# A change to a kernel

A Trainium2 kernel in raw Bass. Each change is traced through the code before it is run; then its result is given, and at the end why.

## The inputs

The reference program's inputs, by name, type and shape:

~~~text
x: float32 [4, 256, 256]
ctx_2048: float32 [4, 512, 256]
mask_Bx1xSxS2_ff0: float32 [4, 1, 256, 512]
mask_BxS2_bf1: bool [4, 512]
mask_BxS2_ik0: int32 [4, 512]
L0_xattn_ln1_scale: float32 [256]
L0_xattn_ln1_offset: float32 [256]
L0_xattn_wq1: float32 [256, 2048]
L0_xattn_bq1: float32 [2048]
L0_xattn_wk1: float32 [256, 2048]
L0_xattn_bk1: float32 [2048]
L0_xattn_wv1: float32 [256, 2048]
L0_xattn_bv1: float32 [2048]
L0_xattn_wo1: float32 [2048, 256]
L0_xattn_bo1: float32 [256]
L0_xattn_bias_k1: float32 [1, 1, 16, 128]
L0_xattn_bias_v1: float32 [1, 1, 16, 128]
L0_xattn_ln2_scale: float32 [256]
L0_xattn_ln2_offset: float32 [256]
L0_xattn_wq2: float32 [256, 2048]
L0_xattn_bq2: float32 [2048]
L0_xattn_wk2: float32 [256, 2048]
L0_xattn_bk2: float32 [2048]
L0_xattn_wv2: float32 [256, 2048]
L0_xattn_bv2: float32 [2048]
L0_xattn_wo2: float32 [2048, 256]
L0_xattn_bo2: float32 [256]
L0_xattn_bias_k2: float32 [1, 1, 16, 128]
L0_xattn_bias_v2: float32 [1, 1, 16, 128]
L0_xattn_ln_mlp_scale: float32 [256]
L0_xattn_ln_mlp_offset: float32 [256]
L0_xattn_w_fc1: float32 [256, 1024]
L0_xattn_b_fc1: float32 [1024]
L0_xattn_w_fc2: float32 [1024, 256]
L0_xattn_b_fc2: float32 [256]
L1_xattn_Wq: float32 [256, 256]
L1_xattn_bq: float32 [256]
L1_xattn_Wk: float32 [256, 64]
L1_xattn_bk: float32 [64]
L1_xattn_Wv: float32 [256, 64]
L1_xattn_bv: float32 [64]
L1_xattn_Wo: float32 [256, 256]
L1_xattn_bo: float32 [256]
L1_xattn_gamma: float32 [256]
L1_xattn_beta: float32 [256]
L2_xattn_Wq: float32 [256, 256]
L2_xattn_Wk: float32 [256, 256]
L2_xattn_Wv: float32 [256, 256]
L2_xattn_Wo: float32 [256, 256]
L2_xattn_ln_gamma: float32 [256]
L2_xattn_ln_beta: float32 [256]
L2_xattn_gate: float32 [1]
L3_xattn_q_w: float32 [256, 256]
L3_xattn_q_b: float32 [256]
L3_xattn_kv_w: float32 [256, 512]
L3_xattn_kv_b: float32 [512]
L3_xattn_out_w: float32 [256, 256]
L3_xattn_out_b: float32 [256]
L3_xattn_postnorm_w: float32 [256]
L3_xattn_mlp_w1: float32 [256, 1024]
L3_xattn_mlp_b1: float32 [1024]
L3_xattn_mlp_w2: float32 [1024, 256]
L3_xattn_mlp_b2: float32 [256]
~~~

## The kernel

This version passes the check below. Parts that the changes do not touch are left out, as marked.

~~~python
import numpy as np
import concourse.bass as bass
from concourse import mybir
from contextlib import ExitStack
FP32 = mybir.dt.float32
FP32R = mybir.dt.float32r
INT32 = mybir.dt.int32
UINT8 = mybir.dt.uint8
ALU = mybir.AluOpType
ACT = mybir.ActivationFunctionType
AX = mybir.AxisListType
P = 128
B, Q, S, D = 4, 256, 512, 256
# ... lines 14 to 16 left out
KD = D // P
QT = Q // P
# ... lines 19 to 55 left out
class Shared:
    def __init__(self, nc, ctx):
        sb = lambda n, s, d=FP32: ctx.enter_context(nc.sbuf_tensor(n, s, d))
# ... lines 59 to 62 left out
        self.bank = [ctx.enter_context(nc.psum_tensor(f"bank{i}", [P, 2, 512], FP32)) for i in range(4)]
# ... lines 64 to 128 left out
def attention0(nc, sh, packs, ln_cols, u_init, wq_dram, lk_dram, bq_lk_dram, passes=2, pairs=NP0):
# ... lines 130 to 141 left out
    with ExitStack() as ctx:
        sb = lambda n, s, d=FP32: ctx.enter_context(nc.sbuf_tensor(n, s, d))
# ... lines 144 to 186 left out
        t_bank = lambda g: sh.one(3 + g % 2)
# ... lines 188 to 226 left out
        def _(pool):
# ... lines 228 to 259 left out
            with pool.Fori(0, passes) as a:
                with pool.Fori(0, pairs) as hp:
# ... lines 262 to 265 left out
                    for g in range(N0):
                        b, hh, qt = g // 4, g // 2 % 2, g % 2
# ... lines 268 to 304 left out
        def _(pe):
# ... lines 306 to 357 left out
            def scores(it, g):
                b, hh, qt = g // 4, g // 2 % 2, g % 2
# ... lines 360 to 434 left out
        def _(act):
# ... lines 436 to 456 left out
            def exp(it, g):
# ... lines 458 to 463 left out
                b, hh, qt = g // 4, g // 2 % 2, g % 2
                act.activation(learned_e[:, at], lk_pair[:, b * QT + qt, hh:hh + 1], ACT.Exp, bias=neg_max[:, at],
                               scale=-1.0).then_inc(learned_e_ready, 1)
            def pt_high_part(it, g):
# ... lines 468 to 472 left out
                act.activation(pt_hi[:, u % 2, :, g % 2 * P:(g % 2 + 1) * P],
                               t_bank(g).rearrange("p (s q) -> p s q", s=ST), ACT.Copy).then_inc(pt_high, 1)
# ... lines 475 to 520 left out
        def _(dve):
# ... lines 522 to 553 left out
            def tile_max(it, g):
                b, hh, qt = g // 4, g // 2 % 2, g % 2
# ... lines 556 to 655 left out
        self.name, self.NH, self.HD, self.KVH, self.SK, self.scale = name, heads, hd, kv_heads, keys, scale
# ... lines 657 to 663 left out
        self.KT = keys // P
        self.parts = 1 if keys <= 512 else 2
        self.PW = keys // self.parts
# ... lines 667 to 681 left out
        last = 2 * self.UQ - 1
# ... lines 683 to 696 left out
ROWS = 65
MASKED = 1e30
def small_attention(nc, sh, L, k_src, weights, cols_dram, rows_dram, mask_dram, gate_dram, dest):
    HD, UQ, GT, KH, SK, KT, PW = L.HD, L.UQ, L.GT, L.KH, L.SK, L.KT, L.PW
# ... lines 701 to 709 left out
    with ExitStack() as ctx:
        sb = lambda n, s, d=FP32: ctx.enter_context(nc.sbuf_tensor(L.name + n, s, d))
# ... lines 712 to 719 left out
        q_full = sb("q_full", [P, KD, Q])
        q_part = [sb(f"q_{n}", [P, KD, Q], FP32R) for n in ("hi", "lo")]
        k_part = [sb(f"k_{n}", [P, L.KK, SK], FP32R) for n in ("hi", "lo")]
        q_stack = [sb(f"q_stack{i}", [ROWS, 4, Q], FP32R) for i in range(2)]
        k_stack = [sb(f"k_stack{i}", [ROWS, KH, SK], FP32R) for i in range(2)]
        values = sb("values", [P, KT, L.KVH, 32])
        pt = sb("pt", [P, 2, 4, KT, P])
        probs = sb("probs", [P, L.NPB, SK])
        if key_mask:
            zeros = sb("zeros", [P, 1, 1])
            mask_raw = sb("mask_raw", [B, S], mask_dram.dtype)
            mask_bias = sb("mask_bias", [B, S])
# ... lines 732 to 735 left out
        av_sb = sb("av_sb", [P, P])
        inv = sb("inv", [P, 4])
        attn, result = (w_raw[:, i, 0:QT * D].rearrange("p (t d) -> p t d", t=QT) for i in range(2))
        attn_hi, attn_lo = sb("attn_hi", [P, KD, Q], FP32R), sb("attn_lo", [P, KD, Q], FP32R)
        q_rows = nc.dram_tensor(L.name + "_q_rows", (B, 2, D, Q), FP32).ap()
        k_rows = nc.dram_tensor(L.name + "_k_rows", (B, 2, L.KF, SK), FP32).ap()
        names = ("queries_stored keys_stored0 keys_stored1 weights_loaded small_loaded x_loaded src_loaded mask_loaded mask_copied mask_row_steps setup_done "
                 "w_high w_split cols_ready gate_ready chunk_done chunk_high chunk_used q_full_ready q_high "
                 "scores_ready max_ready exp_ready turned pt_copied_dve pt_copied_act mix_done mix_used "
                 "attn_high inv_ready result_ready stack_loaded0 stack_loaded1 waits_taken_dve waits_taken_sp")
        (queries_stored, keys_stored0, keys_stored1, weights_loaded, small_loaded, x_loaded, src_loaded, mask_loaded, mask_copied, mask_row_steps, setup_done,
         w_high, w_split, cols_ready, gate_ready, chunk_done, chunk_high, chunk_used, q_full_ready, q_high,
         scores_ready, max_ready, exp_ready, turned, pt_copied_dve, pt_copied_act, mix_done, mix_used,
         attn_high, inv_ready, result_ready, stack_loaded0, stack_loaded1, waits_taken_dve, waits_taken_sp) = map(sem, names.split())
        stack_loaded = (stack_loaded0, stack_loaded1)
# ... lines 751 to 767 left out
        def _(sp):
            def load_src(b):
                sp.dma_start(x_b[:], sh.xs[:, bass.ds(b * QT, QT), :]).then_inc(x_loaded, 16)
# ... lines 771 to 780 left out
            def store_keys(b, kk):
                sp.wait_ge(chunk_used, L.chunk_count(b - 1, ("k", (kk, L.parts - 1))))
                for n in range(2):
                    sp.dma_start(k_rows[bass.ds(b, 1), n, kk * L.KP:(kk + 1) * L.KP].rearrange("o p q -> (o p) q"),
                                 k_part[n][0:L.KP, kk, :].bitcast(FP32)).then_inc(keys_stored[kk], 16)
            def query_stack(b, qd):
                if qd == 0:
                    sp.wait_ge(queries_stored, (b + 1) * 32)
                for r in range(3):
                    sp.dma_start(q_stack[qd % 2][r * HD:(r + 1) * HD, :, :].bitcast(FP32),
                                 q_rows[bass.ds(b, 1), int(r == 2), qd * 4 * HD:(qd + 1) * 4 * HD, :]
                                 .rearrange("o (h d) q -> d (o h) q", d=HD)).then_inc(stack_loaded[qd % 2], 16)
            def key_stack(b, qd):
# ... lines 794 to 797 left out
                for r in range(3):
                    sp.dma_start(k_stack[qd % 2][r * HD:(r + 1) * HD, :, :].bitcast(FP32),
                                 k_rows[bass.ds(b, 1), int(r == 1), qd * KH * HD:(qd + 1) * KH * HD, :]
                                 .rearrange("o (h d) q -> d (o h) q", d=HD)).then_inc(stack_loaded[qd % 2], 16)
                if key_mask:
                    sp.dma_start(k_stack[qd % 2][ROWS - 1:ROWS, :, 0:S].bitcast(FP32),
                                 mask_row[:, bass.ds(b, 1), :].broadcast_to([1, KH, S])).then_inc(stack_loaded[qd % 2], 16)
# ... lines 805 to 825 left out
            if key_mask:
                sp.dma_start(mask_raw[:], mask_dram).then_inc(mask_loaded, 16)
                sp.wait_ge(mask_row_steps, 1)
                sp.dma_start(mask_row[:], mask_bias[:]).then_inc(mask_loaded, 16)
# ... lines 830 to 832 left out
            sp.wait_ge(setup_done, STACKS_SET)
# ... lines 834 to 844 left out
        def _(pool):
            for i in range(2):
                pool.memset(q_stack[i][:].bitcast(FP32), 0.0).then_inc(setup_done, 1)
                pool.memset(k_stack[i][:].bitcast(FP32), 0.0).then_inc(setup_done, 1)
            pool.wait_ge(setup_done, 4)
            if key_mask:
                for i in range(2):
                    pool.memset(q_stack[i][ROWS - 1:ROWS, :, :].bitcast(FP32), 1.0).then_inc(setup_done, 1)
            else:
                pool.nop().then_inc(setup_done, 2)
            pool.wait_ge(setup_done, STACKS_SET)
            pool.memset(values[:], 0.0).then_inc(setup_done, 1)
            pool.wait_ge(setup_done, STACKS_SET + 1)
            pool.memset(values[:, :, :, HD:HD + 1], 1.0).then_inc(setup_done, 1)
            pool.wait_ge(setup_done, STACKS_SET + 2)
            if key_mask:
                pool.memset(zeros[:], 0.0).then_inc(setup_done, 1)
            else:
                pool.nop().then_inc(setup_done, 1)
        @block.tensor
        def _(pe):
            def chunk(it, x, start=False):
# ... lines 867 to 884 left out
                elif kind == "k":
                    kk, part = c
# ... lines 887 to 900 left out
            def scores(it, g):
                qd, qt, h = g // 8, g // 4 % 2, g % 4
                if g % 8 == 0:
                    pe.wait_ge(stack_loaded[qd % 2], stack_count(it, qd))
# ... lines 905 to 974 left out
        def _(act):
            def chunk(it, x, start=False):
# ... lines 977 to 988 left out
                elif kind == "k":
                    kk, part = c
                    if not start:
                        act.wait_ge(keys_stored[kk], (it + 1) * 32)
                    act.activation(k_part[0][0:L.KP, kk, part * PW:(part + 1) * PW], c_bank[0:L.KP, 0:PW],
                                   ACT.Identity, bias=cols[0:L.KP, 2 + kk:3 + kk]).then_inc(chunk_high, 1)
# ... lines 995 to 1002 left out
            def pt_part(it, g):
                for c in range(L.parts):
                    m = part_of(g, c)
                    if m % 2 == 1:
                        act.wait_ge(turned, TURN.after(it, m))
                        act.wait_ge(mix_done, pt_free(it, g))
                        act.activation(pt[:, g // 4 % 2, g % 4, c * TP:(c + 1) * TP, :],
                                       sh.one(4 + m % 2)[:, 0:PW].rearrange("p (s q) -> p s q", s=TP), ACT.Copy)\
                           .then_inc(pt_copied_act, 1)
            def mix(it, x):
                kind, j = x
                if kind == "av":
                    act.wait_ge(mix_done, MIX.after(it, L.n_mix[x]))
                    act.activation(av_sb[:], m_bank[:, 0:P], ACT.Copy).then_inc(mix_used, 1)
                elif kind == "turn":
                    act.wait_ge(mix_done, MIX.after(it, L.n_mix[x]))
                    act.activation(attn_hi[:], m_bank.rearrange("p (k q) -> p k q", k=KD), ACT.Copy).then_inc(attn_high, 1)
            def round_of(it, first=False, last=False):
                for g in range(GT):
# ... lines 1022 to 1025 left out
                    elif not last:
# ... lines 1027 to 1040 left out
            for k in range(KD):
                for n in range(2):
                    part = slice(n * (L.W // 2), (n + 1) * (L.W // 2))
# ... lines 1044 to 1058 left out
        def _(dve):
            def chunk(it, x, start=False):
# ... lines 1061 to 1067 left out
                elif kind == "q":
                    if not start:
                        dve.wait_ge(queries_stored, (it + 1) * 32)
                    dve.tensor_copy(q_part[0][:], q_full[:]).then_inc(q_high, 1)
                    dve.wait_ge(q_high, it + 2)
                    dve.tensor_tensor(q_part[1][:], q_full[:], q_part[0][:].bitcast(FP32), ALU.subtract).then_inc(chunk_used, 1)
                elif kind == "k":
                    kk, part = c
                    keys = slice(part * PW, (part + 1) * PW)
                    dve.scalar_tensor_tensor(k_part[1][0:L.KP, kk, keys], c_bank[0:L.KP, 0:PW], cols[0:L.KP, 2 + kk:3 + kk],
                                             k_part[0][0:L.KP, kk, keys].bitcast(FP32), ALU.add, ALU.subtract)\
                       .then_inc(chunk_used, 1)
                else:
                    for t in range(L.VC):
                        last = dve.tensor_tensor(
                            values[:, c * L.VC + t, :, 0:HD],
                            c_bank[:, t * L.KF:(t + 1) * L.KF].rearrange("p (h d) -> p h d", d=HD),
                            rows[:, 0:L.KF].rearrange("p (h d) -> p h d", d=HD), ALU.add)
                    last.then_inc(chunk_used, 1)
            def tile_max(it, g):
# ... lines 1088 to 1090 left out
                qt = g // 4 % 2
                dve.tensor_tensor_reduce(out=probs[:, g % L.NPB, :].rearrange("p (c k) -> p c k", c=L.parts), in0=s_bank(g),
                                         in1=zeros[:].broadcast_to([P, L.parts, PW]) if key_mask else mask[:, qt:qt + 1, :], scale=-1.0, scalar=3e38,
                                         op0=ALU.add, op1=ALU.min, accum_out=neg_max[:, g % L.NPB:g % L.NPB + 1])\
                   .then_inc(max_ready, 1)
            def pt_part(it, g):
                for c in range(L.parts):
                    m = part_of(g, c)
                    if m % 2 == 0:
                        dve.wait_ge(turned, TURN.after(it, m))
                        dve.wait_ge(mix_done, pt_free(it, g))
                        dve.tensor_copy(pt[:, g // 4 % 2, g % 4, c * TP:(c + 1) * TP, :],
                                        sh.one(4 + m % 2)[:, 0:PW].rearrange("p (s q) -> p s q", s=TP))\
                           .then_inc(pt_copied_dve, 1)
            def mix(it, x):
                kind, j = x
                n = MIX.after(it, L.n_mix[x])
                if kind == "back":
                    dve.wait_ge(mix_done, n)
                    by_head = m_bank[:, 0:P].rearrange("p (h d) -> p h d", h=4)
                    dve.reciprocal(inv[:], by_head[:, :, HD]).then_inc(inv_ready, 1)
                    dve.wait_ge(inv_ready, it * halves + j + 1)
                    at = (j // 2) * 4 * HD
                    dve.tensor_tensor(attn[:, j % 2, at:at + 4 * HD].rearrange("p (h d) -> p h d", h=4), by_head[:, :, 0:HD],
                                      inv[:].rearrange("p (h o) -> p h o", o=1).broadcast_to([P, 4, HD]), ALU.mult)\
                       .then_inc(mix_used, 1)
                elif kind == "turn":
# ... lines 1118 to 1120 left out
                elif kind == "out":
                    dve.wait_ge(mix_done, n)
                    for t in range(QT):
                        last = dve.scalar_tensor_tensor(result[:, t, :], m_bank[:, t * D:(t + 1) * D], gate[:],
# ... lines 1125 to 1127 left out
                    at = bass.ds(it * QT, QT)
                    dve.tensor_tensor(dest[:, at, :], result, sh.xs[:, at, :], ALU.add).then_inc(result_ready, 1)
# ... lines 1130 to 1134 left out
            def round_of(it, first=False, last=False):
                for g in range(GT):
                    if g + L.max_ahead < GT:
                        tile_max(it, g + L.max_ahead)
                    elif not last:
# ... lines 1140 to 1153 left out
            for k in range(KD):
                for n in range(2):
                    dve.wait_ge(w_high, 2 * k + n + 1)
                    part = slice(n * (L.W // 2), (n + 1) * (L.W // 2))
# ... lines 1158 to 1164 left out
            for x in L.early:
                chunk(-1, x, start=True)
                if x[0] == "x" and key_mask:
                    dve.wait_ge(mask_loaded, 16)
                    dve.tensor_scalar(mask_bias[:], mask_raw[:], 0.0, -MASKED, ALU.is_equal, ALU.mult).then_inc(mask_row_steps, 1)
            dve.wait_ge(setup_done, SETUP)
# ... lines 1171 to 1180 left out
class Masked:
    def __init__(self, name, keys, scale):
        self.name, self.SK, self.scale = name, keys, scale
        self.KT = keys // P
        self.U = self.KT // 2
# ... lines 1186 to 1188 left out
        self.PW = keys if keys <= 512 else keys // 2
        self.parts = keys // self.PW
        segs = [("ctx", 0, S)] + ([("x", S, self.SX)] if self.SX else [])
        order = [("x", 0), ("x", 1)]
        for b in range(B):
            order += [("q", b)] + [("k", b, kk, seg) for kk in range(KD) for seg in segs]
            order += [("v", b, c) for c in range(self.KT // 2)] + ([("x", b + 2)] if b + 2 < B else [])
# ... lines 1196 to 1202 left out
        self.bank_of = [n % 8 if n < self.first else 5 + (n - self.first) % 3 for n in range(len(order))]
        self.bank_before = [max([m for m in range(n) if self.bank_of[m] == self.bank_of[n]], default=None) for n in range(len(order))]
        self.low_banks = max(m for m in range(len(order)) if self.bank_of[m] < 4) + 1
# ... lines 1206 to 1212 stand in the diff
    src_hi, src_lo = k_src
    gated = gate_dram is not None
    with ExitStack() as ctx:
        sb = lambda n, s, d=FP32: ctx.enter_context(nc.sbuf_tensor(L.name + n, s, d))
        sem = semaphores(nc, ctx, L.name)
        w_raw = sb("w_raw", [P, KD, L.W])
        w_hi, w_lo = sb("w_hi", [P, KD, L.W], FP32R), sb("w_lo", [P, KD, L.W], FP32R)
        cols = sb("cols", [P, 4])
# ... lines 1221 to 1237 stand in the diff
        shift = [s[0:8, 0, 0:P] for s in x_t]
# ... lines 1239 to 1249 stand in the diff
                 "st_done exp_done av_done av_copied back_done back_copied inv_ready back_used turn_done turn_copied attn_high attn_ready out_done out_copied result_steps result_ready")
        (weights_loaded, small_loaded, mask_loaded, mask_ready, mask_stored, w_high, w_split, setup_done, values_blank, cols_ready, gate_ready,
         chunk_done, chunk_high, chunk_used, q_high, q_stored, k_stored0, k_stored1,
         stack_loaded0, stack_loaded1, stack_loaded2, stack_loaded3, scores_done, max_done, shift_turned, shift_high, shift_copied, shift_ready, shift_loaded,
         st_done, exp_done, av_done, av_copied, back_done, back_copied, inv_ready, back_used, turn_done, turn_copied, attn_high, attn_ready, out_done, out_copied,
         result_steps, result_ready) = map(sem, names.split())
        k_stored = (k_stored0, k_stored1)
        stack_loaded = (stack_loaded0, stack_loaded1, stack_loaded2, stack_loaded3)
# ... lines 1258 to 1263 left out
        av_bank = sh.one(7)[:, 0:Q]
        s_pair = lambda n: sh.bank[n % 2][:]
        ring, ring_index = [("shift", 0)], {}
        for G in range(2, NG + 4):
            for s in range(NS):
                if 0 <= G - 2 < NG:
                    ring.append(("st", G - 2, s))
                if s == 2 and 0 <= G - 1 < NG:
                    ring.append(("shift", G - 1))
# ... lines 1273 to 1280 left out
        t_bank = lambda use: sh.one(4 + ring_index[use] % 3)
        back_bank = lambda G: t_bank(("back", G))[:, 0:2 * P]
        shift_bank = lambda G: t_bank(("shift", G))[0:8, 0:P]
        def bank_free(engine, use):
# ... lines 1285 to 1288 left out
            if before[0] == "st":
                engine.wait_ge(exp_done, before[1] * NS + before[2] + 1)
            elif before[0] == "shift":
                engine.wait_ge(shift_copied, before[1] + 1)
            elif before[0] == "back":
                engine.wait_ge(back_copied, before[1] + 1)
            elif before[0] == "turn":
                engine.wait_ge(turn_copied, before[1] + 1)
# ... lines 1297 to 1303 stand in the diff
            if t * P < S:
                return [s[:, :, b * S + t * P:b * S + (t + n) * P] for s in (src_hi, src_lo)]
# ... lines 1306 to 1308 left out
        def _(sp):
            def load_stacks(G):
                b, kk, h8 = G // 4, G // 2 % 2, G % 2 * 4
                if G % 4 == 0:
                    sp.wait_ge(q_stored, (b + 1) * 48)
                if G % 2 == 0:
                    sp.wait_ge(k_stored[kk], (b + 1) * 48 * len(L.segs))
                if G >= 4:
# ... lines 1317 to 1340 stand in the diff
                    sp.dma_start(q_rows[b, :, r * P:(r + 1) * P, :].rearrange("k p q -> p k q"),
                                 q_part[r // 2][:].bitcast(FP32)).then_inc(q_stored, 16)
                for kk in range(KD):
                    for seg in L.segs:
                        _, at, n = seg
                        sp.wait_ge(chunk_used, L.n_chunk["k", b, kk, seg] + 1)
                        for r in range(3):
                            sp.dma_start(k_rows[b, kk, r * P:(r + 1) * P, at:at + n],
                                         k_part[r % 2][:, kk, at:at + n].bitcast(FP32)).then_inc(k_stored[kk], 16)
# ... lines 1350 to 1354 left out
                if G + 3 < NG:
                    load_stacks(G + 3)
# ... lines 1357 to 1369 stand in the diff
            for G in range(NG + 4):
                if 0 <= G - 4 < NG and (G - 4) % 4 == 3:
                    b = (G - 4) // 4
# ... lines 1373 to 1377 left out
                    pool.tensor_copy(attn_hi[:], attn_full).then_inc(attn_high, 1)
                    pool.wait_ge(attn_high, b + 1)
                    pool.tensor_tensor(attn_lo[:], attn_full, attn_hi[:].bitcast(FP32), ALU.subtract).then_inc(attn_ready, 1)
# ... lines 1381 to 1393 stand in the diff
                    for t in range(QT):
                        last = pool.tensor_tensor(attn[:, t, at:at + 4 * HD].rearrange("p (h d) -> p h d", h=4),
                                                  back_sb[:, t, :].rearrange("p (h d) -> p h d", h=4)[:, :, 0:HD],
                                                  inv[:, t, :].rearrange("p (h o) -> p h o", o=1).broadcast_to([P, 4, HD]), ALU.mult)
                    last.then_inc(back_used, 1)
                if 0 <= G - 4 < NG and (G - 4) % 4 == 3:
                    b = (G - 4) // 4
                    at = slice(b * QT, (b + 1) * QT)
                    pool.wait_ge(out_copied, b + 1)
                    for t in range(QT):
                        pool.tensor_tensor(result[:, t, :], result[:, t, :], rows[:, D:2 * D], ALU.add).then_inc(result_steps, 1)
                    pool.wait_ge(result_steps, (b + 1) * QT)
                    pool.tensor_tensor(dest[:, at, :], result[:], sh.xs[:, at, :], ALU.add).then_inc(result_ready, 1)
        @block.tensor
        def _(pe):
            def chunk(n):
                kind, b = L.chunks[n][0:2]
                bank = sh.one(L.bank_of[n])
                if L.bank_before[n] is not None:
                    pe.wait_ge(chunk_used, L.bank_before[n] + 1)
                if kind == "x":
                    for k in range(KD):
                        for t in range(QT):
                            last = pe.transpose(bank[:, k * Q + t * P:k * Q + (t + 1) * P],
                                                sh.xs[:, b * QT + t, k * P:(k + 1) * P], sh.ident[:])
                elif kind == "q":
                    pe.wait_ge(w_split, 4)
                    pe.wait_ge(chunk_used, L.n_chunk["x", b] + 1)
                    for half in range(KD):
                        at = slice(half * P, (half + 1) * P)
                        for k in range(KD):
                            last = mm3(pe, bank[:, half * Q:(half + 1) * Q], w_hi[:, k, at], w_lo[:, k, at],
                                       x_t[0][:, k, b * Q:(b + 1) * Q], x_t[1][:, k, b * Q:(b + 1) * Q], k == 0, k == KD - 1)
                elif kind == "k":
                    kk, (_, key, width) = L.chunks[n][2:]
                    at = slice(D + kk * P, D + (kk + 1) * P)
                    hi, lo = key_tile(b, key // P, width // P)
                    for k in range(KD):
                        last = mm3(pe, bank[:, 0:width], w_hi[:, k, at], w_lo[:, k, at], hi[:, k, :], lo[:, k, :], k == 0, k == KD - 1)
                else:
                    at = slice(2 * D, 3 * D)
                    for t in range(2):
                        hi, lo = key_tile(b, 2 * L.chunks[n][2] + t)
                        for k in range(KD):
                            last = mm3(pe, bank[:, t * D:(t + 1) * D], hi[:, k, :], lo[:, k, :], w_hi[:, k, at], w_lo[:, k, at],
                                       k == 0, k == KD - 1)
                last.then_inc(chunk_done, 1)
            def scores(G, i):
                pair, qt = i // 2, i % 2
                n = G * 4 + i
                if i == 0:
                    pe.wait_ge(stack_loaded[G % 4], (G // 4 + 1) * 64)
                if L.parts == 1:
# ... lines 1447 to 1463 stand in the diff
                if G == 0:
                    pe.wait_ge(chunk_used, max(n for n in range(N_CHUNKS) if L.bank_of[n] == 4) + 1)
                bank_free(pe, ("shift", G))
# ... lines 1467 to 1488 stand in the diff
                pe.wait_ge(av_copied, G + 1)
                bank_free(pe, ("back", G))
                for qt in range(QT):
                    last = pe.transpose(back_bank(G)[:, qt * P:(qt + 1) * P], av_sb[:, qt * P:(qt + 1) * P], sh.ident[:])
                last.then_inc(back_done, 1)
            def turn(b):
                pe.wait_ge(back_used, 4 * b + 4)
                bank_free(pe, ("turn", b))
                for k in range(KD):
                    for t in range(QT):
                        last = pe.transpose(t_bank(("turn", b))[:, k * Q + t * P:k * Q + (t + 1) * P],
                                            attn[:, t, k * P:(k + 1) * P], sh.ident[:])
                last.then_inc(turn_done, 1)
            def outward(b):
                pe.wait_ge(attn_ready, b + 1)
                bank_free(pe, ("out", b))
                at = slice(3 * D, 4 * D)
                for t in range(QT):
                    for k in range(KD):
                        last = mm3(pe, t_bank(("out", b))[:, t * D:(t + 1) * D],
# ... lines 1509 to 1511 left out
            for n in range(N_CHUNKS):
# ... lines 1513 to 1515 left out
                        pe.wait_ge(chunk_used, L.low_banks)
                    scores(*L.lead[n])
# ... lines 1518 to 1524 stand in the diff
                    if 0 <= G - 2 < NG:
                        scores_turned(G - 2, s)
                    if G < NG and s in pair_slots:
                        scores(G, pair_slots[s])
                    for late in range(2):
                        if s + late * NS in av_slots and 0 <= G - 2 - late < NG:
                            for k in range(2):
                                av(G - 2 - late, 2 * av_slots[s + late * NS] + k)
# ... lines 1533 to 1541 left out
        def _(act):
            def chunk(n):
                kind, b = L.chunks[n][0:2]
                bank = sh.one(L.bank_of[n])
                if kind != "v":
                    act.wait_ge(chunk_done, n + 1)
                if kind == "x":
                    act.activation(x_t[0][:, :, b * Q:(b + 1) * Q], bank.rearrange("p (k q) -> p k q", k=KD), ACT.Copy)\
                       .then_inc(chunk_high, 1)
                elif kind == "q":
# ... lines 1552 to 1555 left out
                    for half in range(KD):
                        last = act.activation(q_full[:, half, :], bank[:, half * Q:(half + 1) * Q], ACT.Identity,
                                              bias=cols[:, half:half + 1], scale=L.scale)
                    last.then_inc(chunk_high, 1)
                elif kind == "k":
                    kk, (_, key, width) = L.chunks[n][2:]
                    if b >= 1:
                        act.wait_ge(k_stored[kk], b * 48 * len(L.segs))
                    act.activation(k_part[0][:, kk, key:key + width], bank[:, 0:width], ACT.Identity,
                                   bias=cols[:, 2 + kk:3 + kk]).then_inc(chunk_high, 1)
            def exp(G, s):
                u, h = s // 4, head_order[s % 4]
                act.wait_ge(st_done, G * NS + s + 1)
                n = unit(G, u)
                if n >= 2:
# ... lines 1571 to 1576 stand in the diff
            act.dma_start(rows[:], rows_dram.partition_broadcast(P)).then_inc(small_loaded, 16)
            if gated:
                act.dma_start(gate[:], gate_dram.partition_broadcast(P)).then_inc(small_loaded, 16)
            act.wait_ge(weights_loaded, 16)
            for k in range(KD):
                for n in range(2):
                    part = slice(n * (L.W // 2), (n + 1) * (L.W // 2))
                    act.activation(w_hi[:, k, part], w_raw[:, k, part], ACT.Copy).then_inc(w_high, 1)
            if gated:
                act.wait_ge(small_loaded, NSM * 16)
                act.activation(gate[:], gate[:], ACT.Tanh).then_inc(gate_ready, 1)
# ... lines 1588 to 1594 stand in the diff
                act.wait_ge(shift_high, G + 1)
                act.activation(shift_full, shift_bank(G), ACT.Copy).then_inc(shift_copied, 1)
            for n in range(N_CHUNKS):
# ... lines 1598 to 1600 left out
            for G in range(2, NG + 4):
                for s in range(NS):
                    if s == 3 and 0 <= G - 1 < NG:
                        shift_copies(G - 1)
                    if s == 6 and 0 <= G - 3 < NG:
                        act.wait_ge(back_done, G - 2)
                        if G - 3 > 0:
                            act.wait_ge(back_used, G - 3)
                        act.activation(back_sb, back_bank(G - 3).rearrange("p (t q) -> p t q", t=QT), ACT.Copy).then_inc(back_copied, 1)
                    if s == 0 and 0 <= G - 4 < NG and (G - 4) % 4 == 3:
# ... lines 1611 to 1624 stand in the diff
                        exp(G - 2, s)
        @block.vector
        def _(dve):
            def chunk(n):
                kind, b = L.chunks[n][0:2]
                bank = sh.one(L.bank_of[n])
# ... lines 1631 to 1634 left out
                if kind == "x":
                    dve.tensor_tensor(x_t[1][:, :, b * Q:(b + 1) * Q], bank.rearrange("p (k q) -> p k q", k=KD),
                                      x_t[0][:, :, b * Q:(b + 1) * Q].bitcast(FP32), ALU.subtract).then_inc(chunk_used, 1)
                elif kind == "q":
                    if b >= 1:
                        dve.wait_ge(q_stored, b * 48)
                    dve.tensor_copy(q_part[0][:], q_full[:]).then_inc(q_high, 1)
                    dve.wait_ge(q_high, b + 1)
                    dve.tensor_tensor(q_part[1][:], q_full[:], q_part[0][:].bitcast(FP32), ALU.subtract).then_inc(chunk_used, 1)
                elif kind == "k":
                    kk, (_, key, width) = L.chunks[n][2:]
                    at = slice(key, key + width)
# ... lines 1647 to 1656 stand in the diff
            def maxima(G, i):
                pair, qt = i // 2, i % 2
                n = G * 4 + i
                if G >= 2 and i == 0:
                    dve.wait_ge(shift_turned, G - 1)
                to = neg_max[:, G % 2, :].rearrange("p (h t) -> p h t", h=2)[:, :, pair * 2 + qt]
                if L.parts == 1:
                    dve.wait_ge(scores_done, 2 * n + 2)
                    dve.tensor_reduce(to, s_pair(n), AX.X, ALU.max, negate=True).then_inc(max_done, 1)
                else:
                    for half in range(2):
# ... lines 1668 to 1673 stand in the diff
                    part = slice(n * (L.W // 2), (n + 1) * (L.W // 2))
                    dve.tensor_tensor(w_lo[:, k, part], w_raw[:, k, part], w_hi[:, k, part].bitcast(FP32), ALU.subtract)\
                       .then_inc(w_split, 1)
            dve.wait_ge(mask_loaded, 16)
            dve.wait_ge(mask_ready, 1)
            dve.tensor_scalar(mask_bias[:, 0, 0:S], mask_raw, 0.0, -MASKED, ALU.is_equal, ALU.mult).then_inc(mask_ready, 1)
# ... lines 1680 to 1689 left out
            for G in range(2, NG + 4):
                for s in range(NS):
                    if G < NG and s in pair_slots:
                        maxima(G, pair_slots[s])
                    if s == 2 and 0 <= G - 3 < NG:
# ... lines 1695 to 1702 stand in the diff
                        dve.wait_ge(back_copied, done + 1)
                        by_head = back_sb.rearrange("p t (h d) -> p t h d", h=4)
                        if done:
                            dve.wait_ge(back_used, done)
                        dve.reciprocal(inv[:], by_head[:, :, :, HD]).then_inc(inv_ready, 1)
# ... lines 1708 to 1713 left out
def norm_stream_and_context(nc, sh, rows_dram, ctx_dram, cols_dram, out_hi, out_lo):
    CT = C // P
    with ExitStack() as ctx:
        sb = lambda n, s, d=FP32: ctx.enter_context(nc.sbuf_tensor("n2" + n, s, d))
# ... lines 1718 to 1750 left out
        def _(act):
            act.wait_ge(x_var_ready, 1)
            act.activation(x_root[:], x_var[:], ACT.Sqrt).then_inc(x_root_ready, 1)
            for b in range(B):
                at = slice(b * ST, (b + 1) * ST)
# ... lines 1756 to 1779 left out
        def _(dve):
# ... lines 1781 to 1788 left out
            for b in range(B):
# ... lines 1790 to 1795 left out
                at = slice(b * ST, (b + 1) * ST)
                dve.wait_ge(mv_ready, (b + 1) * ST)
                dve.tensor_scalar(var[:, at], mv[:, at, 1], 1e-5, None, ALU.add).then_inc(var_ready, 1)
            for b in range(B):
                at = slice(b * ST, (b + 1) * ST)
# ... lines 1801 to 1818 left out
def mlp(nc, sh, name, tokens, gelu, rms, eps, w1_dram, w2_dram, cols_dram, b2_dram, out_dram=None):
    HT = T // 2
    with ExitStack() as ctx:
        sb = lambda n, s, d=FP32: ctx.enter_context(nc.sbuf_tensor(name + n, s, d))
# ... lines 1823 to 2003 left out
def layouts(get):
# ... lines 2005 to 2010 left out
    row = lambda *v: np.concatenate(v)[None]
# ... lines 2012 to 2030 left out
        sh = Shared(nc, ctx)
# ... lines 2032 to 2057 left out
~~~

## The check

Each version is built for the chip and then run in the instruction-level simulator with its race detector on. The run must end, and the outputs must be finite and agree with the reference within bounds. A version can fail by a data race, a semaphore race, a deadlock, NaN or inf, wrong values, a read of memory that it has not written, or a refusal by the build. The simulator fills memory that was never written with NaN and refuses most reads of bytes that still belong to an earlier tile. The race detector takes semaphore waits and drains, with what follows from them, as order. Queue order serves between TensorE's matmuls and transposes, except in the row-tile case below; on another engine it does not order a compute instruction's write after an earlier compute instruction's read, whatever the distance. It also counts as data races, when nothing orders them, two engines on one PSUM bank and 32-partition quadrant, reads included; two matmuls from different row tiles of one tiling mode into one bank and quadrant; and two Pool instructions in which different Q7 cores both read or both write the same 16 partitions, the cores being counted from each operand's start partition. A wait on an engine's compute instruction covers its earlier compute instructions. Most reads of SBUF or PSUM bytes last written under another tensor's name are refused, padding included.

## Change 1, to the kernel above

~~~diff
--- before.py
+++ after.py
@@ -1206,7 +1206,7 @@
 M2 = Masked("l2", 512, 0.25)
 M3 = Masked("l3", 768, 1.0 / 16)
 NH, HD, H8 = 16, 16, 8
-ROWS_S, ROWS_T = 49, 51
+ROWS_K, ROWS_S, ROWS_T = 49, 97, 99
 NG = 4 * B
 def key_masked_attention(nc, sh, L, k_src, weights, cols_dram, rows_dram, mask_dram, gate_dram, dest):
     SK, KT, U, NS, PW = L.SK, L.KT, L.U, L.NS, L.PW
@@ -1221,17 +1221,16 @@
         rows = sb("rows", [P, 2 * D])
         gate = sb("gate", [P, 1])
         x_t = [sb(f"x_t_{n}", [P, KD, T], FP32R) for n in ("hi", "lo")]
-        q_full = sb("q_full", [P, KD, Q])
         q_part = [sb(f"q_{n}", [P, KD, Q], FP32R) for n in ("hi", "lo")]
         k_part = [sb(f"k_{n}", [P, KD, SK], FP32R) for n in ("hi", "lo")]
-        q_stack = [sb(f"q_stack{i}", [P, 2, Q], FP32R) for i in range(4)]
+        q_stack = [sb(f"q_stack{i}", [P, 4, Q], FP32R) for i in range(4)]
         k_stack = [sb(f"k_stack{i}", [P, 2, SK], FP32R) for i in range(4)]
-        values = sb("values", [P, B, KT, NH, 32])
+        values = sb("values", [P, B, KT, NH * (HD + 1) + 15])
         pt = [sb(f"pt{i}", [P, 4, 2, Q]) for i in range(2)]
         scratch = w_raw[:].rearrange("p k w -> p (k w)")
-        late = sb("late", [P, 3 * D])
-        attn, av_sb = late[:, 0:QT * D].rearrange("p (t d) -> p t d", t=QT), late[:, QT * D:QT * D + Q]
-        mask_bias = late[0:B, 0:SK].rearrange("b (o k) -> b o k", o=1)
+        attn = scratch[:, 4 * D:6 * D].rearrange("p (t d) -> p t d", t=QT)
+        av_sb = scratch[:, 6 * D:6 * D + Q]
+        mask_bias = pt[1][0:B, :, :, :].rearrange("b h s q -> b (h s q)")[:, 0:SK].rearrange("b (o k) -> b o k", o=1)
         mask_words = S // 4 if mask_dram.dtype == UINT8 else S
         mask_raw = pt[0][0:B, :, :, :].rearrange("b h s q -> b (h s q)")[:, 0:mask_words].bitcast(mask_dram.dtype)
         neg_max = sb("neg_max", [P, 2, 8])
@@ -1239,11 +1238,11 @@
         shift_full = scratch[0:8, 3 * D:3 * D + P]
         back_sb = scratch[:, 2 * D:2 * D + QT * P].rearrange("p (t q) -> p t q", t=QT)
         inv = sb("inv", [P, QT, 4])
-        result = q_full
         attn_full = scratch[:, 0:KD * Q].rearrange("p (k q) -> p k q", k=KD)
+        q_full = result = attn_full
         attn_hi, attn_lo = q_part
         q_rows = nc.dram_tensor(L.name + "_q_rows", (B, KD, 3 * HD * H8, Q), FP32).ap()
-        k_rows = nc.dram_tensor(L.name + "_k_rows", (B, KD, ROWS_S * H8, SK), FP32).ap()
+        k_rows = nc.dram_tensor(L.name + "_k_rows", (B, KD, ROWS_K * H8, SK), FP32).ap()
         names = ("weights_loaded small_loaded mask_loaded mask_ready mask_stored w_high w_split setup_done values_blank cols_ready gate_ready "
                  "chunk_done chunk_high chunk_used q_high q_stored k_stored0 k_stored1 "
                  "stack_loaded0 stack_loaded1 stack_loaded2 stack_loaded3 scores_done max_done shift_turned shift_high shift_copied shift_ready shift_loaded "
@@ -1297,7 +1296,6 @@
             else:
                 engine.wait_ge(out_copied, before[1] + 1)
         head_order = (0, 2, 1, 3)
-        pair_of = lambda h: (h // 2 * 64, h % 2)
         unit = lambda G, u: G * U + u
         av_slots = {4 * u + 6: u for u in range(U)}
         def key_tile(b, t, n=1):
@@ -1317,24 +1315,23 @@
                     sp.wait_ge(st_done, (G - 3) * NS)
                 for half in range(2):
                     at = h8 + 2 * half
-                    sp.dma_start(k_stack[G % 4][half * 64:half * 64 + ROWS_S, :, :].bitcast(FP32),
-                                 k_rows[b, kk].rearrange("(r h) k -> r h k", h=H8)[:, at:at + 2, :]).then_inc(stack_loaded[G % 4], 16)
-                    sp.dma_start(q_stack[G % 4][half * 64:half * 64 + 3 * HD, :, :].bitcast(FP32),
+                    n = 3 * HD + half
+                    sp.dma_start(k_stack[G % 4][half * 3 * HD:half * 3 * HD + n, :, :].bitcast(FP32),
+                                 k_rows[b, kk].rearrange("(r h) k -> r h k", h=H8)[0:n, at:at + 2, :]).then_inc(stack_loaded[G % 4], 16)
+                    sp.dma_start(q_stack[G % 4][half * 3 * HD:(half + 1) * 3 * HD, 2 * half:2 * half + 2, :].bitcast(FP32),
                                  q_rows[b, kk].rearrange("(r h) q -> r h q", h=H8)[:, at:at + 2, :]).then_inc(stack_loaded[G % 4], 16)
             def load_shift(G):
                 sp.wait_ge(shift_ready, G + 1)
-                for half in range(2):
-                    for n in range(2):
-                        row = half * 64 + ROWS_S + n
-                        sp.dma_start(q_stack[G % 4][row:row + 1, :, :].bitcast(FP32),
-                                     shift[n][half * 4:half * 4 + 4, :].bitcast(FP32)).then_inc(shift_loaded, 16)
+                for n in range(2):
+                    sp.dma_start(q_stack[G % 4][ROWS_S + n:ROWS_S + n + 1, :, :].bitcast(FP32),
+                                 shift[n].bitcast(FP32)).then_inc(shift_loaded, 16)
             sp.dma_start(w_raw[:], weights.rearrange("(k p) w -> p k w", p=P)).then_inc(weights_loaded, 16)
             sp.dma_start(mask_raw, mask_dram).then_inc(mask_loaded, 16)
             sp.wait_ge(mask_ready, 2)
             for kk in range(KD):
                 sp.dma_start(k_rows[:, kk, 3 * HD * H8:, :], mask_bias.broadcast_to([B, H8, SK])).then_inc(mask_stored, 16)
             sp.wait_ge(mask_stored, 32)
-            sp.wait_ge(setup_done, 8)
+            sp.wait_ge(setup_done, 12)
             for b in range(B):
                 sp.wait_ge(chunk_used, L.n_chunk["q", b] + 1)
                 for r in range(3):
@@ -1357,13 +1354,10 @@
         @block.gpsimd
         def _(pool):
             def blank_values(b):
-                pool.memset(values[:, b], 0.0).then_inc(values_blank, 1)
-                pool.wait_ge(values_blank, 2 * b + 1)
-                pool.memset(values[:, b, :, :, HD:HD + 1], 1.0).then_inc(values_blank, 1)
+                pool.memset(values[:, b], 1.0).then_inc(values_blank, 1)
             pool.memset(mask_bias, 0.0).then_inc(mask_ready, 1)
             blank_values(0)
             for i in range(4):
-                pool.memset(q_stack[i][:].bitcast(FP32), 1.0).then_inc(setup_done, 1)
                 pool.memset(k_stack[i][:].bitcast(FP32), 1.0).then_inc(setup_done, 1)
             for b in range(1, B):
                 blank_values(b)
@@ -1381,13 +1375,11 @@
                 if 0 <= G - 1 < NG:
                     pool.wait_ge(shift_copied, G)
                     if G > 1:
-                        pool.wait_ge(shift_loaded, (G - 1) * 64)
+                        pool.wait_ge(shift_loaded, (G - 1) * 32)
                     pool.tensor_tensor(shift[1], shift_full, shift[0].bitcast(FP32), ALU.subtract).then_inc(shift_ready, 1)
                 if 0 <= G - 3 < NG:
                     done = G - 3
                     pool.wait_ge(inv_ready, done + 1)
-                    if done == 0:
-                        pool.wait_ge(mask_stored, 32)
                     if done % 4 == 0 and done:
                         pool.wait_ge(turn_done, done // 4)
                     at = done % 4 * 4 * HD
@@ -1447,17 +1439,15 @@
                     if n >= 2:
                         pe.wait_ge(max_done, n - 1)
                     for half in range(2):
-                        at = slice(half * 64, half * 64 + ROWS_S)
-                        pe.matmul(s_pair(n)[:, half, :], q_stack[G % 4][at, pair, qt * P:(qt + 1) * P],
-                                  k_stack[G % 4][at, pair, :], start=True, stop=True).then_inc(scores_done, 1)
+                        pe.matmul(s_pair(n)[:, half, :], q_stack[G % 4][0:ROWS_S, 2 * half + pair, qt * P:(qt + 1) * P],
+                                  k_stack[G % 4][0:ROWS_S, pair, :], start=True, stop=True).then_inc(scores_done, 1)
                 else:
                     for half in range(2):
-                        at = slice(half * 64, half * 64 + ROWS_S)
                         if n >= 1:
                             pe.wait_ge(max_done, 2 * n + half - 1)
                         for c in range(2):
-                            last = pe.matmul(sh.bank[half][:, c, 0:PW], q_stack[G % 4][at, pair, qt * P:(qt + 1) * P],
-                                             k_stack[G % 4][at, pair, c * PW:(c + 1) * PW], start=True, stop=True)
+                            last = pe.matmul(sh.bank[half][:, c, 0:PW], q_stack[G % 4][0:ROWS_S, 2 * half + pair, qt * P:(qt + 1) * P],
+                                             k_stack[G % 4][0:ROWS_S, pair, c * PW:(c + 1) * PW], start=True, stop=True)
                         last.then_inc(scores_done, 1)
             def shift_rows(G):
                 pe.wait_ge(max_done, (G + 1) * NSC)
@@ -1467,22 +1457,21 @@
                 pe.matmul(shift_bank(G), neg_max[:, G % 2, :], sh.ident[:], start=True, stop=True).then_inc(shift_turned, 1)
             def scores_turned(G, s):
                 u, h = s // 4, head_order[s % 4]
-                base, pair = pair_of(h)
                 if s == 0:
-                    pe.wait_ge(shift_loaded, (G + 1) * 64)
+                    pe.wait_ge(shift_loaded, (G + 1) * 32)
                 bank_free(pe, ("st", G, s))
-                rows_of = slice(base, base + ROWS_T)
                 for k in range(2):
                     at = slice((2 * u + k) * P, (2 * u + k + 1) * P)
-                    last = pe.matmul(t_bank(("st", G, s))[:, k * Q:(k + 1) * Q], k_stack[G % 4][rows_of, pair, at],
-                                     q_stack[G % 4][rows_of, pair, :], start=True, stop=True)
+                    last = pe.matmul(t_bank(("st", G, s))[:, k * Q:(k + 1) * Q], k_stack[G % 4][0:ROWS_T, h % 2, at],
+                                     q_stack[G % 4][0:ROWS_T, h, :], start=True, stop=True)
                 last.then_inc(st_done, 1)
             def av(G, i):
                 pe.wait_ge(exp_done, G * NS + (i // 2 + 1) * 4)
                 if i == 0 and G > 0:
                     pe.wait_ge(av_copied, G)
                 for h in range(4):
-                    last = pe.matmul(av_bank[h * 32:(h + 1) * 32, :], values[:, G // 4, i, G % 4 * 4 + h, :],
+                    at = (G % 4 * 4 + h) * (HD + 1)
+                    last = pe.matmul(av_bank[h * 32:(h + 1) * 32, :], values[:, G // 4, i, at:at + 32],
                                      pt[unit(G, i // 2) % 2][:, h, i % 2, :], start=i == 0, stop=i == KT - 1)
                 last.then_inc(av_done, 1)
             def back(G):
@@ -1518,7 +1507,7 @@
                 if n == L.shift_after:
                     shift_rows(0)
             pe.wait_ge(chunk_used, N_CHUNKS)
-            pe.wait_ge(values_blank, 2 * B)
+            pe.wait_ge(values_blank, B)
             pair_slots = {0: 0, 2: 1, 4: 2, 6: 3} if L.parts == 1 else {0: 0, 3: 1, 6: 2, 9: 3}
             for G in range(2, NG + 4):
                 for s in range(NS):
@@ -1571,6 +1560,8 @@
                     act.wait_ge(av_done, (n - 1) * 2)
                 if n == 0:
                     act.wait_ge(mask_ready, 2)
+                elif n == 1:
+                    act.wait_ge(mask_stored, 32)
                 act.activation(pt[n % 2][:, h, :, :], t_bank(("st", G, s)).rearrange("p (s q) -> p s q", s=2), ACT.Exp)\
                    .then_inc(exp_done, 1)
             act.dma_start(cols[:], cols_dram).then_inc(small_loaded, 16)
@@ -1588,7 +1579,7 @@
             def shift_copies(G):
                 act.wait_ge(shift_turned, G + 1)
                 if G:
-                    act.wait_ge(shift_loaded, G * 64)
+                    act.wait_ge(shift_loaded, G * 32)
                 act.activation(shift[0], shift_bank(G), ACT.Copy).then_inc(shift_high, 1)
                 if G:
                     act.wait_ge(shift_ready, G)
@@ -1611,14 +1602,12 @@
                         b = (G - 4) // 4
                         act.wait_ge(turn_done, b + 1)
                         if b:
-                            act.wait_ge(attn_ready, b)
+                            act.wait_ge(result_ready, b)
                         act.activation(attn_full, t_bank(("turn", b)).rearrange("p (k q) -> p k q", k=KD), ACT.Copy)\
                            .then_inc(turn_copied, 1)
                     if s == OUT_SLOT + 1 and 0 <= G - 4 < NG and (G - 4) % 4 == 3:
                         b = (G - 4) // 4
                         act.wait_ge(out_done, b + 1)
-                        if b:
-                            act.wait_ge(result_ready, b)
                         act.activation(result[:], t_bank(("out", b)).rearrange("p (t d) -> p t d", t=QT), ACT.Copy,
                                        scale=gate[:]).then_inc(out_copied, 1)
                     if 0 <= G - 2 < NG:
@@ -1647,10 +1636,10 @@
                     dve.scalar_tensor_tensor(k_part[1][:, kk, at], bank[:, 0:width], cols[:, 2 + kk:3 + kk],
                                              k_part[0][:, kk, at].bitcast(FP32), ALU.add, ALU.subtract).then_inc(chunk_used, 1)
                 else:
-                    dve.wait_ge(values_blank, 2 * b + 2)
+                    dve.wait_ge(values_blank, b + 1)
                     t = 2 * L.chunks[n][2]
                     for i in range(2):
-                        last = dve.tensor_tensor(values[:, b, t + i, :, 0:HD],
+                        last = dve.tensor_tensor(values[:, b, t + i, 0:NH * (HD + 1)].rearrange("p (h d) -> p h d", h=NH)[:, :, 0:HD],
                                                  bank[:, i * D:(i + 1) * D].rearrange("p (h d) -> p h d", d=HD),
                                                  rows[:, 0:D].rearrange("p (h d) -> p h d", d=HD), ALU.add)
                     last.then_inc(chunk_used, 1)
@@ -1668,6 +1657,9 @@
                         dve.wait_ge(scores_done, 2 * n + half + 1)
                         dve.tensor_reduce(to[:, half:half + 1], sh.bank[half][:, :, 0:PW], AX.XY, ALU.max, negate=True)\
                            .then_inc(max_done, 1)
+            for i in range(4):
+                dve.memset(q_stack[i][0:6 * HD].bitcast(FP32), 0.0).then_inc(setup_done, 1)
+                dve.memset(q_stack[i][6 * HD:P].bitcast(FP32), 1.0).then_inc(setup_done, 1)
             for k in range(KD):
                 for n in range(2):
                     dve.wait_ge(w_high, 2 * k + n + 1)
@@ -1695,8 +1687,6 @@
                         dve.wait_ge(av_done, (G - 2) * KT)
                         if G - 3 > 0:
                             dve.wait_ge(back_done, G - 3)
-                        else:
-                            dve.wait_ge(mask_stored, 32)
                         dve.tensor_copy(av_sb, av_bank).then_inc(av_copied, 1)
                     if s == 7 and 0 <= G - 3 < NG:
                         done = G - 3
~~~

### Trace

1. The hunks in diff order.
 - Constants: `ROWS_K, ROWS_S, ROWS_T = 49, 97, 99`.
 - SBUF: `q_stack` widens to 4 columns of Q. `values` is packed to 17 columns per head plus 15. `late` and the separate `q_full` go. `attn` and `av_sb` move into `w_raw`, `mask_bias` into `pt[1]`, and `q_full = result = attn_full`.
 - `k_rows` is sized by `ROWS_K`.
 - SP: stack loads go to rows 0..47 and 48.., shift loads become 2 DMAs, and `setup_done` is awaited at 12.
 - Pool: one memset per batch of `values`, no `q_stack` memsets, `shift_loaded` by 32, and the `mask_stored` wait removed.
 - PE: operands span rows 0:97 or 0:99, `values` is sliced by `at:at+32`, and `values_blank` is awaited at B.
 - ACT: `mask_stored` wait at n == 1, `shift_loaded` by 32, and a `result_ready` wait before `attn_full`.
 - DVE: `values_blank` at b + 1, new destination view, 8 new memsets, and a `mask_stored` wait removed.

2. Stack contents. For half 0, n = 48: `k_stack` rows 0..47. For half 1, n = 49: rows 48..96, whose last row is source row 48, the mask. `k_rows[:, kk, 384:, :]` has 392 - 384 = 8 rows, matching `[B, H8, SK]`. In `q_stack`, half 0 fills rows 0..47 of columns 0:2, and half 1 fills rows 48..95 of columns 2:4. The other blocks keep the DVE zero, `q_stack[i][0:6 * HD]` being rows 0..95. Row 96 keeps 1.0. Head 3 (half 1, pair 1) sums zeros times keys of head 1, its own 48 rows and one mask. Head 0 takes the mask from half 1's copy, and the same mask row is broadcast to all eight heads. The score is unchanged.

3. Does the turned product still match? `k_stack[0:99, h % 2]` with `q_stack[0:99, h]` uses h = 2 * half + pair. Rows 97 and 98 of `k_stack` stay 1.0, because the highest loaded row is 96. `neg_max` orders its eight columns half, pair, qt. `shift[n]` therefore has 8 × 128 = 1024 values in the order of `[1, 4, 256]`, the size of the destination row. Four rows into `[1, 2, 256]` used the same regrouping. Rows 97 and 98 take hi and lo. This matches.

4. Are the new operands legal? The DVE memsets start at partitions 0 (96 partitions) and 96 (32 partitions). Matmul operands both start at 0, so the two old row positions 0 and 64 become one. The DMA destinations at 48, 97 and 98 keep partitions in dim 0, as the Trainium skill's DMA page requires. Score outputs remain 512 or `PW` wide in one bank.

5. Setup count: Pool gives 4 increments, DVE 4 × 2 = 8, total 12, and SP waits for 12. The DVE memsets precede every DVE wait, so nothing can hold them. All stack DMAs follow that wait in SP order. The total can be met only by all twelve, so this is ordered.

6. Counts of `shift_loaded`. Group 0 gives 32, PE waits (0 + 1) * 32. At group 1 ACT waits 32 and Pool, with G = 2, waits (2 - 1) * 32 = 32. The last, 15, has ACT waiting for 480 and PE for 512 of 16 × 32 = 512. Could increments of two groups mix? `load_shift(G)` needs `shift_ready` G + 1, which Pool gives only after the earlier group's full count. They cannot mix. `stack_loaded` remains 4 DMAs, 64 per turn.

7. Packed `values`. The last head is at 15 * 17 = 255, and 255 + 32 = 287 = 272 + 15, exactly the row. Columns 0..15 are values and 16 is the 1.0 left by the memset. Columns 17..31 are the next head's values, or the 1.0 padding for head 15. They land in output rows 17..31 of the 32-row block, while later reads take `0:HD` and `HD` only. Are the extra rows ever unset? The memset covers the whole batch, and PE waits `chunk_used` N_CHUNKS before av. DVE for b = 0 waits 1, for b = 3 waits 4 of 4, all Pool increments in order. `0:272` as 16 × 17 is a valid view. No NaN enters.

8. `w_raw` as scratch, width 1024 per k and so 2048 columns by the `4 * D` slice: `attn_full` 0..511, `back_sb` 512..767, `shift_full` 768..895, `attn` 1024..1535, `av_sb` 1536..1791. They are disjoint. Does ACT's first `q_full` write overrun DVE reads of `w_raw`? PE's q chunk has `pe.wait_ge(w_split, 4)`, and ACT waits its `chunk_done`. All four subtractions, and ACT's own reads through `w_high`, come first. `attn` and `av_sb` are written in the main loop, later still. All accesses use the name `w_raw`.

9. The triple alias. Batch 3's `q_full` is read by DVE in a chunk counted by `chunk_used`. PE waits N_CHUNKS before the loop that produces `turn_done`, on which ACT's first `attn_full` write waits. Within a batch ACT writes `result` after `out_done`, PE's `outward` waits `attn_ready` b + 1, and that increment follows both Pool reads. For b = 1, ACT waits `result_ready` 1 before `attn_full`; Pool gave it after its final read at G = 7, four groups earlier. For b = 3 the wait is 3. The removed wait before `result` is implied by this one. Pool's `result_ready` 1 needs nothing from batch 1's turn, so no cycle appears. The reuse guard for `q_full` between batches in the prologue lies in lines 1552 to 1555, left out and untouched.

10. `mask_bias` in `pt[1]`. Pool memsets it, DVE writes after `mask_ready` 1, SP stores after 2. Which write hits `pt[1]` first? `exp` for unit 1 does, and `elif n == 1` waits for 32, the full count of both stores. Unit 0 goes to `pt[0]`, holding `mask_raw`, and waits `mask_ready` 2. Later odd units follow in ACT order with `av_done` waits. The two dropped `mask_stored` waits guarded `late`, which is gone; `attn` and `av_sb` no longer share bytes with the mask. The mask stores depend on nothing from ACT, so the wait ends.

11. Stack reuse: load G = 4 waits `st_done` (G - 3) * NS = NS, which covers every group 0 turned read and the earlier PE score reads. The wider operands read rows only of the same slot. `load_shift` touches rows 97 and 98, outside score reads 0:97. No overlap is left unordered.

12. Space, with KT = 6: `values` falls from 49152 to 27552 bytes, `late` frees 3072, `q_full` 2048, and `q_stack` adds 8192. For KT = 4, `values` falls from 32768 to 18368. Both shrink.

13. Forecast: no printed line shows a fault. The riskiest new access is the `attn_full` write over `result` of the previous batch, closed by `act.wait_ge(result_ready, b)`; next is `exp` over `mask_bias`, closed by the n == 1 wait. The remaining doubt is the hidden guard on `q_full`. A pass is expected.

Verdict before the run: it passes the check (chance of passing: 87 in 100).

### Result

The version passed the check. It also gave the right result on a Trainium2 chip.

## Why change 1 passed

A near version failed with a data race:

~~~text
RaceCondition: Serialization hazard (Pool instruction with Q7 core 6 writing SBUF partitions 96-111 then Pool instruction with Q7 core 0 writing SBUF partitions 96-111): the earlier instruction is Pool instruction #957 and engine Pool is only synchronized with Pool instructions through #955 when the current instruction issues; two Q7 cores both reading, or both writing, the same 16 SBUF partitions at the same time can corrupt data and hang the Pool engine (seen on trn2 hardware). Make the Pool engine wait for the earlier instruction's completion before it issues the current one.
Earlier instruction:
[cut]
~~~

From that version to this one:

~~~diff
--- before.py
+++ after.py
@@ -1359,7 +1359,5 @@
             blank_values(0)
             for i in range(4):
-                pool.memset(q_stack[i][0:6 * HD].bitcast(FP32), 0.0).then_inc(setup_done, 1)
-                pool.memset(q_stack[i][6 * HD:P].bitcast(FP32), 1.0).then_inc(setup_done, 1)
-                pool.memset(k_stack[i][6 * HD:P].bitcast(FP32), 1.0).then_inc(setup_done, 1)
+                pool.memset(k_stack[i][:].bitcast(FP32), 1.0).then_inc(setup_done, 1)
             for b in range(1, B):
                 blank_values(b)
@@ -1660,4 +1658,7 @@
                         dve.tensor_reduce(to[:, half:half + 1], sh.bank[half][:, :, 0:PW], AX.XY, ALU.max, negate=True)\
                            .then_inc(max_done, 1)
+            for i in range(4):
+                dve.memset(q_stack[i][0:6 * HD].bitcast(FP32), 0.0).then_inc(setup_done, 1)
+                dve.memset(q_stack[i][6 * HD:P].bitcast(FP32), 1.0).then_inc(setup_done, 1)
             for k in range(KD):
                 for n in range(2):
~~~

The easiest place to break was the initialisation of `q_stack`, which now needs 0.0 in rows 0 to 95 and 1.0 from row 96. The second memset starts at partition 96. On Pool, the Q7 cores are counted from the operand's start partition, so core 0 writes 96-111 there. In an operand starting at 0, core 6 writes them.

The near version issued `pool.memset(q_stack[i][6 * HD:P]...)` and `pool.memset(k_stack[i][6 * HD:P]...)` soon after `blank_values(0)`, with no wait between. The message reports core 6, then core 0, writing 96-111. The earlier instruction is likely the full-height `values` memset, the only such one before that loop; the message does not print the pair. Different tensors do not help, since the rule concerns partitions. The rule comes from the check and the message.

Here DVE runs both `q_stack` memsets, and Pool runs `pool.memset(k_stack[i][:].bitcast(FP32), 1.0)` from partition 0. The printed Pool operands of `key_masked_attention` all start at 0, so each core keeps its own partitions. The count still closes: 4 Pool plus 8 DVE increments meet `sp.wait_ge(setup_done, 12)`.

The trace in hindsight. The forecast was right. One sentence of step 10 is false: the mask stores do depend on ACT, since SP waits `mask_ready` 2, which DVE gives only after its `w_high` waits, and ACT gives `w_high`. Those ACT copies come before every `exp`, so the conclusion that the n == 1 wait ends still holds. Steps 2, 3, 5, 7, 9 and 10 carry the pass: the zero blocks, the shift rows, the setup count of 12, the packed columns up to 287, the shared `attn_full` and the mask wait. Step 4 places the memsets at 0 and 96 on DVE, but no step tests the Pool operands for Q7 cores, the risk that the near version's run shows. Step 9 rested on left-out lines for the `q_full` guard between batches; the result settles that doubt for the simulator's check, and the chip run gave the right result.

To carry over. When a change splits a Pool memset by partition range, work out which Q7 core writes each 16 partitions from each operand's start, and compare it with neighbouring Pool instructions that have no wait between, even on other tensors.
